# A change to a kernel

A Trainium2 kernel in Tile. Each change is traced through the code before it is run; then its result is given, and at the end why.

## The kernel

This version passes the check below. Parts that the changes do not touch are left out, as marked.

~~~python
from contextlib import ExitStack, contextmanager
import concourse.bass as bass
import concourse.tile as tile
from concourse import mybir
from concourse.masks import make_identity
from concourse._compat import with_exitstack
F32 = mybir.dt.float32
BF16 = mybir.dt.bfloat16
I32 = mybir.dt.int32
U8 = mybir.dt.uint8
F8 = mybir.dt.float8e4
F32R = mybir.dt.float32r
# ... lines 13 to 16 left out
def binary(
# ... lines 18 to 22 left out
    adj_t: bass.AP,
# ... lines 24 to 36 left out
):
    nc = tc.nc
    P = 128
    N, D = x.shape
    assert D == P
    T = -(-N // P)
    TF = N // P
    NPAD = T * P
# ... lines 45 to 48 left out
    BLK = list(zip(CUTS[:-1], CUTS[1:]))
    E0 = [(c, min(c + 512, N)) for c in range(0, N, 512)]
    TILES = [range(c // P, min(c // P + 4, T)) for c, _ in E0]
    NB = len(E0)
    CUT = 3 * 512
    NLAST = 4
    def rows(t):
        return min(P, N - t * P)
    def cols(t):
        return slice(t * P, (t + 1) * P)
    def vcols(t):
        return slice(t * P, t * P + rows(t))
    def tiles_of(b):
        return slice(TILES[b][0], TILES[b][-1] + 1)
    def spans(b):
        lo = E0[b][0]
        return slice(lo, lo + len(TILES[b]) * P)
    nc.scalar.preload_act_table_set("natural_log_exp_and_others")
    dram = ctx.enter_context(tc.tile_pool(name="dram", bufs=1, space=bass.MemoryType.DRAM))
    const = ctx.enter_context(tc.tile_pool(name="const", bufs=1))
    big = ctx.enter_context(tc.tile_pool(name="big", bufs=1))
# ... lines 70 to 92 left out
    def load(name, shape, src, queue):
        t = const.tile(shape, F32, name=name)
        queue.dma_start(t, src)
        return t
    def vectors(name, vs, queue):
        row = const.tile([len(vs), P], F32, name=name + "_r")
        for i, v in enumerate(vs):
            queue.dma_start(row[i : i + 1, :], v.rearrange("(o p) -> o p", o=1))
# ... lines 101 to 123 left out
    row_b = big.tile([P, NPAD], F32, name="row_b")
# ... lines 125 to 133 left out
    def layernorm(b, dst, factor=None):
# ... lines 135 to 142 left out
        for q, t in enumerate(TILES[b]):
# ... lines 144 to 162 left out
    odd = const.tile([P, T], F32, name="odd")
    nc.gpsimd.memset(odd, 0.0)
# ... lines 165 to 172 left out
    def fill(src, t):
        a = stream.tile([P, N], F32, tag="a", name="a")
        if rows(t) < P:
            nc.gpsimd.memset(a, 0.0)
        nc.sync.dma_start(a[: rows(t), :], src[t * P : t * P + rows(t), :])
        return a
    def convert(t, a):
        return nc.scalar.activation(adjt8[: rows(t), t, :], a[: rows(t), :], AF.Sign, saturate=False)
# ... lines 181 to 183 left out
    AFTER = {4 + 2 * i: t for i, t in enumerate(EARLY)}
    SUMMED = [t for t in range(T - 2) if t % 2 == 0]
    @contextmanager
    def in_order():
# ... lines 188 to 192 left out
        for k, ins in enumerate(traced):
# ... lines 194 to 204 left out
    with ExitStack() as s0:
# ... lines 206 to 217 left out
        ahead_a = {t: fill(adj_t, t) for t in FIRST_T}
        for b in range(NB):
# ... lines 220 to 228 left out
            nc.scalar.activation(row_b[:, spans(b)], p[:, :w], AF.Exp, scale=0.8)
            for half in range(0, len(TILES[b]), 2):
                p = acc_bank(2 + done % 2)
                done += 1
                ts = slice(TILES[b][half], TILES[b][half] + 2)
                pv = p[:, : 2 * (P + 2)].rearrange("p (t w) -> p t w", w=P + 2)
                for q in range(2):
                    nc.tensor.matmul(pv[:, q, :], hT[:, cols(half + q)], w0_ext, start=True, stop=True)
# ... lines 237 to 247 left out
        accs = [acc_bank(b) for b in range(NB)]
# ... lines 249 to 269 left out
        for t in range(T):
            a = fill(adj, t)
            taus[t] = []
            for h, (h0, h1) in enumerate(((0, CUT), (CUT, N))):
                tau = edge.tile([P, h1 - h0], F32, tag=f"tau{h}", name=f"tau{h}")
                taus[t].append(tau)
                nc.vector.scalar_tensor_tensor(
                    tau, row_b[:, h0:h1], sg[:, t : t + 1], a[:, h0:h1], ALU.max, ALU.mult
                )
                if t == SUMMED[0]:
                    nc.vector.tensor_scalar_mul(acc_d[:, h0:h1], tau, es[:, t : t + 1])
                elif t in SUMMED:
                    nc.vector.scalar_tensor_tensor(
                        acc_d[:, h0:h1], tau, es[:, t : t + 1], acc_d[:, h0:h1], ALU.mult, ALU.add
                    )
                if t < T - 2:
                    for b in range(3 * h, 3 * h + 3):
                        numerators(hw[:, t, :], taus[t], b, t == 0, False)
                if t not in SUMMED:
                    den_sums(esw[:, t], tau, h, t == T - 1 and h == 1)
                if t == SUMMED[-1] + 1:
                    den_sums(one_hot, acc_d, h)
            a8 = l0.tile([P, N], F8, tag="a8", name="a8", bufs=2)
            tc.keep_in_program_order(
                nc.scalar.activation(a8, a, AF.Sign, accum_out=deg[:, t : t + 1], saturate=False)
            )
            nc.gpsimd.dma_start(adj8_d[cols(t), :], a8)
            if t in AFTER:
                u = AFTER[t]
                convert(u, fill(adj_t, u))
            if t == 6:
                w1_sb = load("w1_sb", [P, P], w1, nc.sync)
                wn_sb = load("wn_sb", [P, P], w_n, nc.sync)
                wc_sb = load("wc_sb", [P, P], w_c, nc.sync)
                w3_sb = load("w3_sb", [P, P], w3, nc.sync)
            if t == 8:
                a3s = vectors("a3s", (a3[0, :P], a3[0, P:]), nc.sync)
                vecs = vectors("vecs", (b_n, b_c, gamma, beta), nc.sync)
            if t == 10:
                wn_t = transposed("wn_t", wn_sb)
                wc_t = transposed("wc_t", wc_sb)
                w3_ext = with_scores("w3_ext", w3_sb, transposed("w3_t", w3_sb), a3s)
    streaming.close()
# ... lines 313 to 320 stand in the diff
    def halves(hi, lo, src, b):
        ts = tiles_of(b)
        n = len(TILES[b])
        nc.vector.tensor_copy(hi[:, ts, :], src[:, :n, :])
        nc.vector.tensor_sub(lo[:, ts, :], src[:, :n, :], hi[:, ts, :].bitcast(F32))
    def ln_stats(b):
        ts = tiles_of(b)
        for t in TILES[b]:
            nc.vector.bn_stats(st[:, t, :], xs[:, t, :])
        for t in TILES[b]:
            nc.vector.bn_aggr(mv[:, t, :], st[:, t, :])
        inv_sqrt(rstd[:, ts], mv[:, ts, 1], 1e-5)
    def ln_scale(b, factor=None):
        ts = tiles_of(b)
        if factor is not None:
            nc.vector.tensor_mul(rstd[:, ts], rstd[:, ts], factor[:, ts])
        nc.vector.scalar_tensor_tensor(shift[:, ts], mv[:, ts, 0], -1.0, rstd[:, ts], ALU.mult, ALU.mult)
    def ln_apply(b, dst):
        for q, t in enumerate(TILES[b]):
            nc.scalar.activation(
                dst[:, q, :], xs[:, t, :], AF.Relu, bias=shift[:, t : t + 1], scale=rstd[:, t : t + 1]
            )
    def rounded(src, lo, hi, eng):
        m = cast.tile([P, 2048], F32R, tag="m", name="m")
        if eng is nc.scalar:
            nc.scalar.copy(m[:, : hi - lo], src[:, lo:hi])
        else:
            nc.vector.tensor_copy(m[:, : hi - lo], src[:, lo:hi])
        return m
    def to_row(b, acc, eng):
        lo, hi = E0[b]
        (nc.scalar.copy if eng is nc.scalar else nc.vector.tensor_copy)(row_b[:, lo:hi], acc[:, : hi - lo])
    PASSES = ([0, 1, 2, 3], [4, 5])
    first_p, second_p = PASSES
    PHASES = [first_p, second_p, first_p, second_p]
    SLOTS = 4 * T
    width = [sum(E0[b][1] - E0[b][0] for b in p) / 512 for p in PHASES]
    TICK = [sum(width[: k // T]) * T + width[k // T] * (k % T) for k in range(SLOTS)]
    due = [[] for _ in range(SLOTS)]
    def put(tick, f, *args):
        k = max(k for k in range(SLOTS) if TICK[k] <= tick or k == 0)
        due[k].append((tick, len(due[k]), f, args))
# ... lines 363 to 368 left out
    den_sb = edge.tile([66, 512], F32, tag="den_sb", name="den_sb", bufs=1)
    rden = small.tile([P, 4, 2, 3], F32, tag="rden", name="rden", bufs=1)
    st2 = small.tile([P, NB, 6], F32, tag="st2", name="st2", bufs=1)
    tot = small.tile([P, 8], F32, tag="tot", name="tot", bufs=1)
    zs, y0 = {}, {}
    def turn0(b):
        zs[b] = p = bank()
        turned_flat(p, row_b[:, spans(b)], b)
    def add0(b):
        p = zs.pop(b)
        for q, t in enumerate(TILES[b]):
            r = rows(t)
            nc.vector.scalar_tensor_tensor(
                xs[:r, t, :], p[:r, cols(q)], rden[:r, q, b // 3, b % 3 : b % 3 + 1], xs[:r, t, :], ALU.mult, ALU.add
            )
    def norm0(b):
        ln_scale(b, dis)
        y0[b] = normed()
        ln_apply(b, y0[b])
    def halves0(b):
        halves(y_hi, y_lo, y0.pop(b), b)
    def ahead(t):
        late[t] = fill(adj_t, t)
    def degrees():
        nc.vector.scalar_tensor_tensor(rdeg, deg, 0.0, deg, ALU.is_equal, ALU.add)
        nc.vector.reciprocal(rdeg, rdeg)
        p = bank()
        nc.tensor.transpose(p[:T, :P], rdeg, ident)
        nc.vector.tensor_copy(rdeg_t, p[:T, :P])
        nc.sync.dma_start(rdeg_d.rearrange("(t p) -> t p", p=P), rdeg_t)
        nc.vector.tensor_add(bias, vecs[:, 0:1], vecs[:, 1:2])
    tiles_m = {}
    groups = {}
    WIDE = 16
    def load_group(base, g):
        a = stream.tile([P, N], F32, tag="a", name="a")
        k = WIDE if base else 4
        end = N if base else E0[first_p[-1]][1]
        w = end - base if base else N
        v = a.bitcast(F8)[:, : k * w].rearrange("p (q i) -> p q i", q=k)
        n = min(k, T - k * g)
        o = 0 if base else base
        nc.sync.dma_start(
            v[:, :n, o : o + end - base],
            adj8_d[k * g * P : (k * g + n) * P, base:end].rearrange("(q p) i -> p q i", p=P),
        )
        for q in range(n):
            groups[base, k * g + q] = v[:, q, o : o + end - base]
# ... lines 417 to 423 stand in the diff
            by_act = t % 3 == 2
        else:
            by_act = t % 3 == 0
        return nc.scalar if by_act else nc.vector
    def prepare(k):
        if k >= SLOTS:
            return
        phase, t = divmod(k, T)
        base, end = E0[PHASES[phase][0]][0], E0[PHASES[phase][-1]][1]
        if phase < 2:
            tiles_m[k] = rounded(adjt8[:, t, :], base, end, cast_engine(k))
        else:
            tiles_m[k] = rounded(groups[base, t], 0, end - base, cast_engine(k))
    def add_own(k):
        phase, t = divmod(k, T)
        if phase > 1:
            return
        base, end = E0[PHASES[phase][0]][0], E0[PHASES[phase][-1]][1]
        own = vcols(t)
        if base <= own.start < end:
            r = rows(t)
            o = slice(own.start - base, own.stop - base)
            m = tiles_m[k]
            nc.vector.tensor_add(m[:r, o], m[:r, o].bitcast(F32), ident[:r, :r])
    sums_of = {}
    def add_products(k, blocks, pop=True):
        phase, t = divmod(k, T)
        parts = (y_hi, y_lo) if phase < 2 else (h2_hi, h2_lo)
        base = E0[PHASES[phase][0]][0]
        if (phase, blocks[0]) not in sums_of:
            for b in blocks:
                sums_of[phase, b] = acc_bank(b)
        for b in blocks:
            lo, hi = E0[b]
            for i, part in enumerate(parts):
                nc.tensor.matmul(
                    sums_of[phase, b][:, : hi - lo],
                    part[:, t, :],
                    tiles_m[k][:, lo - base : hi - base],
# ... lines 463 to 465 left out
    def weigh1(b):
        zs[b] = p = bank()
        for q in range(len(TILES[b])):
            nc.tensor.matmul(
                p[:, cols(q)], row_b[:, spans(b)][:, cols(q)], w1_sb, start=True, stop=True
            )
    def relu1(b):
        p = zs.pop(b)
        y0[b] = o = lay.tile([P, 4, P], F32, tag="o", name="o", bufs=1)
        for q, t in enumerate(TILES[b]):
            r = rows(t)
            nc.scalar.activation(o[:r, q, :], p[:r, cols(q)], AF.Relu, scale=dis[:r, t : t + 1])
    def add1(b):
        o = y0.pop(b)
        n = len(TILES[b])
        f = [t for t in TILES[b] if t < TF]
        full = slice(f[0], f[-1] + 1)
        nc.vector.tensor_add(xs[:, full, :], xs[:, full, :], o[:, : len(f), :])
        if len(f) < n:
            nc.vector.tensor_add(xs[:TAIL, TF, :], xs[:TAIL, TF, :], o[:TAIL, n - 1, :])
    def norm1(b):
        ln_scale(b)
        h2[b] = normed()
        ln_apply(b, h2[b])
    def halves1(b):
        halves(h2_hi, h2_lo, h2[b], b)
    def turn1(b):
        zs[b] = p = bank()
        turned(p, h2.pop(b), b)
    def copy1(b):
        p = zs.pop(b)
        w = len(TILES[b]) * P
        y0[b] = hT = lay.tile([P, 512], F32, tag="hT", name="hT2")
        nc.scalar.copy(hT[:, :w], p[:, :w])
    def centre1(b):
        lo, hi = E0[b]
        zs[b] = p = bank()
        nc.tensor.matmul(p[:, : hi - lo], wc_t, y0.pop(b)[:, : hi - lo], start=True, stop=True)
    def bias1(b):
        lo, hi = E0[b]
        nc.scalar.activation(row_b[:, lo:hi], zs.pop(b)[:, : hi - lo], AF.Identity, bias=bias)
    def mean2(b):
        lo, hi = E0[b]
        w = hi - lo
        agg = lay.tile([P, 512], F32, tag="hT", name="agg")
        phase = 2 if b in first_p else 3
        nc.vector.tensor_mul(agg[:, :w], sums_of[phase, b][:, :w], rdeg_row[0][:, lo:hi])
        zs[b] = p = bank()
        nc.tensor.matmul(p[:, :w], wn_t, agg[:, :w], start=True, stop=True)
    def add2(b):
        lo, hi = E0[b]
# ... lines 517 to 522 stand in the diff
        nc.sync.dma_start(rdeg_row[0], rdeg_d[:N].partition_broadcast(P))
    def store_t(g):
        n = min(4, TF - 4 * g)
        nc.sync.dma_start(
            adjt8_d[4 * g * P : (4 * g + n) * P, :].rearrange("(q p) i -> p q i", p=P),
            adjt8[:, 4 * g : 4 * g + n, :].bitcast(U8),
        )
# ... lines 530 to 539 stand in the diff
        def last_numerators(b):
            for t in (T - 2, T - 1):
                numerators(hw_last[:, t - T + 2, :], taus[t], b, False, t == T - 1)
        last_numerators(0)
        for g in range(3):
            nc.vector.tensor_copy(den_sb[32 * g : 32 * g + 2, :], den[32 * g : 32 * g + 2, :])
        to_row(0, accs[0], nc.scalar)
        last_numerators(1)
        dent = bank()
        for q in range(4):
            nc.tensor.transpose(dent[:, q * 66 : (q + 1) * 66], den_sb[:, cols(q)], ident[:66, :66])
        dent_v = dent[:, : 4 * 66].rearrange("p (q r) -> p q r", r=66)
        for g in range(3):
            nc.vector.reciprocal(rden[:, :, :, g], dent_v[:, :, 32 * g : 32 * g + 2])
        turn0(0)
        to_row(1, accs[1], nc.scalar)
        add0(0)
        ln_stats(0)
        last_numerators(2)
        prepare(1)
        convert(LATE[0], late[LATE[0]])
        ahead(LATE[3])
        turn0(1)
        add0(1)
# ... lines 564 to 569 stand in the diff
        halves0(0)
        last_numerators(5)
        convert(LATE[1], late[LATE[1]])
        ahead(LATE[4])
        to_row(4, accs[4], nc.vector)
        to_row(5, accs[5], nc.vector)
        edge_pool.__exit__(None, None, None)
        lay_pool = tc.tile_pool(name="lay", bufs=2, side="right", reuse_waits="tile")
        lay = lay_pool.__enter__()
        h2_hi = lay.tile([P, T, P], F32R, tag="h2_hi", name="h2_hi", bufs=1)
        h2_lo = lay.tile([P, T, P], F32R, tag="h2_lo", name="h2_lo", bufs=1)
        put(0, norm0, 1)
        put(4, halves0, 1)
        for b in range(2, NB):
            o = 16 * b - 28
            put(o, turn0, b)
            put(o, add0, b)
            put(o + 4, ln_stats, b)
            put(o + 8, norm0, b)
            put(o + 16, halves0, b)
        for i, t in enumerate(LATE[2:]):
            put(2 + 8 * i, lambda t: convert(t, late[t]), t)
            if i + 5 < len(LATE):
                put(2 + 8 * i, ahead, LATE[i + 5])
        put(56, degrees)
        b_tick, l2_tick, l2b_tick = TICK[T], TICK[2 * T], TICK[3 * T]
        for b in range(NB):
            eng = nc.vector if b % 2 else nc.scalar
            put(b_tick - 0.1 if b in first_p else l2_tick - 0.1, lambda b, e: to_row(b, sums_of[b // 4, b], e), b, eng)
            o = b_tick + 3 + 14 * b
            for after, f in (
                (0, weigh1), (1, relu1), (6, add1), (7.5, ln_stats), (13, norm1), (17, halves1),
                (17, turn1), (18, copy1), (20, centre1), (22, bias1),
            ):
                put(o + after, f, b)
        put(b_tick + 2, load_group, 0, 0)
        put(b_tick + 4, load_group, 0, 1)
# ... lines 607 to 625 stand in the diff
            for _, _, f, args in sorted(due[k], key=lambda d: d[:2]):
                f(*args)
        for b in second_p:
            for k in range(SLOTS - NTAIL2, SLOTS):
                add_products(k, [b])
            mean2(b)
# ... lines 632 to 637 stand in the diff
    inv_sqrt(tot[:, 4:5], tot[:, 1:2], 1e-5)
    nc.vector.tensor_mul(tot[:, 5:6], vecs[:, 2:3], tot[:, 4:5])
    nc.vector.scalar_tensor_tensor(tot[:, 2:3], tot[:, 0:1], -1.0, tot[:, 5:6], ALU.mult, ALU.mult)
    nc.vector.tensor_add(tot[:, 6:7], tot[:, 2:3], vecs[:, 3:4])
    CH = P - 4
    NC = T
    NE = T
    NS = 2 * NE
    NW = NC - 1
    NV = 5
    FAR_DOWN = float(1 << 16)
    xw_d = dram.tile([NPAD, D], F32, name="xw_d")
    pre_d = dram.tile([4 * NC, N], F32R, name="pre_d")
    ctwo_d = dram.tile([NS * P], F32, name="ctwo_d")
    const3 = ctx.enter_context(tc.tile_pool(name="const3", bufs=1, side="right"))
    def iota(name, shape, pattern, mult, base=0):
        o = const3.tile(shape, F32, name=name)
        nc.gpsimd.iota(o, pattern, base=base, channel_multiplier=mult, allow_small_or_imprecise_dtypes=True)
        return o
    def const_op(name, shape, op, *args, dtype=F32):
        o = const3.tile(shape, dtype, name=name)
        op(o, *args)
        return o
    node = iota("node", [P, T], [[P, T]], 1)
    by_ch = iota("by_ch", [P, NC + 1], [[CH, NC + 1]], 0)
    lane = iota("lane", [P, P], [[1, P]], 0)
    part = iota("part", [P, 1], [[0, 1]], 1)
    others = iota("others", [P, T], [[P, T]], -1, base=P - 1)
    nc.vector.tensor_scalar_add(others[:, TF:], others[:, TF:], float(TAIL - P))
    ts_ = nc.vector.tensor_scalar
    valid = const_op("valid", [P, T], ts_, node, float(N), None, ALU.is_lt)
    far = const_op("far", [P, T], ts_, valid, -1.0, 3.0e4, ALU.add, ALU.mult)
    lane_b = const_op("lane_b", [P, P], nc.vector.tensor_copy, lane, dtype=BF16)
    ones_b = const3.tile([P, P], BF16, name="ones_b")
    nc.vector.memset(ones_b, 1.0)
    before = const_op("before", [P, P], ts_, lane, part, None, ALU.is_gt, dtype=BF16)
    b_of = const3.tile([P, 1], F32, name="b_of")
    v_of = const3.tile([P, 1], F32, name="v_of")
    ge_v = const_op("ge_v", [P, NV], ts_, by_ch[:, :NV], float(NC) / CH, None, ALU.mult)
# ... lines 677 to 679 left out
    is_b = const_op("is_b", [P, NC], ts_, lane[:, :NC], b_of, None, ALU.is_equal)
# ... lines 681 to 688 left out
    for i in range(3):
# ... lines 690 to 692 left out
        ts_(hit, lane[:, 1 : 2 * NW + 1], row_of, None, ALU.is_equal)
# ... lines 694 to 696 left out
    for o, m in ((0, is_lo), (1, is_hi)):
        ts_(m, part, float(CH + o), None, ALU.is_equal)
        two = const_op(f"two{o}", [P, 1], ts_, part, float(CH + 2 + o), None, ALU.is_equal)
# ... lines 700 to 705 left out
    pick_b = const3.tile([P, NB, NB], BF16, name="pick_b")
    nc.vector.memset(pick_b, 0.0)
    for b in range(NB):
        nc.vector.memset(pick_b[:, b, b : b + 1], 1.0)
    none_b = const3.tile([P, NB], BF16, name="none_b")
    nc.vector.memset(none_b, 0.0)
    plan = ctx.enter_context(tc.tile_pool(name="plan", bufs=1, side="right", reuse_waits="tile"))
    xw_i = plan.tile([P, NE], I32, name="xw_i")
    row_i = plan.tile([P, NS], I32, name="row_i")
    pre_i = plan.tile([P, NS], I32, name="pre_i")
    sig = plan.tile([P, NE], F32, name="sig")
    c_two = plan.tile([P, NE, 2], F32, name="c_two")
# ... lines 718 to 742 left out
    nc.tensor.matmul(rk[:NB, :], none_b, ones_b[:, None, :].to_broadcast([P, 4, P]), start=True, stop=False)
    def diagonal(b):
        for q, t in enumerate(TILES[b]):
            r = rows(t)
            own = tabs.tile([P, P], BF16, tag="own", name="own", bufs=4)
            nc.vector.scalar_tensor_tensor(
                own[:r, :r], row_b[:r, vcols(t)], r_of[:r, t : t + 1], before[:r, :r], ALU.is_ge, ALU.mult,
                accum_out=tied[:r, t : t + 1],
            )
            nc.tensor.matmul(
                rk[:NB, q * P : q * P + r], pick_b[:r, b, :], own[:r, :r], start=False, stop=(t == T - 1)
            )
    def ranks(b):
        for t in TILES[b]:
            if not t:
                continue
            r = rows(t)
            bits = tabs.tile([P, N], BF16, tag="bits", name="bits", bufs=3)
            if t > 5:
                ts_(bits[:r, : t * P], row_b[:r, : t * P], r_of[:r, t : t + 1], None, ALU.is_gt)
                junk = tabs.tile([P, N], BF16, tag="junk", name="junk", bufs=1)
                nc.scalar.activation(
                    junk[:r, : t * P], bits[:r, : t * P], AF.Identity, accum_out=rowsum[:r, t : t + 1]
                )
            else:
                ts_(
                    bits[:r, : t * P], row_b[:r, : t * P], r_of[:r, t : t + 1], None, ALU.is_gt, ALU.add,
                    accum_out=rowsum[:r, t : t + 1],
                )
            for k in range(NB):
                x0, x1 = E0[k][0], min(E0[k][1], t * P)
                if x1 > x0:
                    nc.tensor.matmul(rk[:NB, : x1 - x0], pick_b[:r, k, :], bits[:r, x0:x1], start=False, stop=False)
        diagonal(b)
    h3s, xws3 = {}, {}
    def refresh(b):
# ... lines 779 to 784 left out
        nc.scalar.activation(z[:, : hi - lo], row_b[:, lo:hi], AF.Relu, bias=tot[:, 6:7], scale=tot[:, 5:6])
# ... lines 786 to 798 left out
    def project(b):
# ... lines 800 to 802 left out
        turned(p, h3s.pop(b), b)
# ... lines 804 to 806 left out
        for half in range(0, n, 2):
            p = bank()
            us = slice(ts.start + half, ts.start + half + 2)
            pv = p[:, : 2 * (P + 2)].rearrange("p (t w) -> p t w", w=P + 2)
            for q in range(2):
                nc.tensor.matmul(pv[:, q, :], hT[:, cols(half + q)], w3_ext, start=True, stop=True)
# ... lines 813 to 815 left out
            for q in range(2):
                t = us.start + q
                nc.scalar.mul(xw[:, half + q, :], pv[:, q, :P], c_scale[:, t : t + 1])
# ... lines 819 to 831 left out
        nc.scalar.copy(row_b[:, spans(b)], p[:, : n * P])
    tc.keep_in_program_order(nc.scalar.preload_act_table_set("natural_log_exp_and_others"))
    refresh(0)
    for b in range(NB):
        if b + 1 < NB:
# ... lines 837 to 840 left out
    ranks(NB - 1)
    rank_pool.__exit__(None, None, None)
    merge = prep.enter_context(tc.tile_pool(name="merge", bufs=1, side="right", reuse_waits="tile"))
    def pieces(name, x, n):
        out = []
        for i in range(n):
            h = tab.tile([P, T], BF16, name=f"{name}{i}")
            nc.vector.tensor_copy(h, x)
            out.append(h)
# ... lines 850 to 865 left out
    nc.vector.tensor_copy(rk_sb[:NB], rk[:NB])
    p = bank()
    for q in range(4):
        nc.tensor.transpose(p[:, q * 8 : q * 8 + NB], rk_sb[:NB, cols(q)], ident[:NB, :NB])
# ... lines 870 to 889 left out
    at_edge = tt("at_edge", [P, T, NC], over(rank, NC), along(by_ch[:, :NC], NC), ALU.is_equal, tag="w3")
# ... lines 891 to 897 left out
    SUMB = [acc_bank(b) for b in range(NB)]
# ... lines 899 to 927 left out
    for t in range(8):
        sums(t, range(NB))
# ... lines 930 to 946 left out
    nc.vector.scalar_tensor_tensor(head, d_idx, 0.0, donor, ALU.is_equal, ALU.mult)
    d_all = tt("d_all", [P, 1], d_key[:, NC - 1 :], d_over[:, NC - 1 :], ALU.add)
    none = tt("none", [P, 1], d_idx[:, NC - 1 :], donor[:, NC - 1 :], ALU.add)
    nc.vector.scalar_tensor_tensor(d_all, none, 0.0, d_all, ALU.is_equal, ALU.subtract)
# ... lines 951 to 963 left out
    def column(name, values, test=None):
        o, v = row(name, 1), row(name + "_v")
        if test is None:
            nc.vector.scalar_tensor_tensor(v[:KB], values[:KB], 1.0, is_b[:KB], ALU.mult, ALU.mult, accum_out=o[:KB])
        else:
            nc.vector.scalar_tensor_tensor(
                v[:KB], key[:KB], test[:KB], values[:KB], ALU.is_lt, ALU.mult, accum_out=o[:KB]
# ... lines 971 to 982 left out
    for i, m in enumerate((ones, by_row, by_own)):
# ... lines 984 to 998 left out
    ts_(early[:NC], lane[:NC, :NE], order_c[:NC], n_own_c[:NC], ALU.is_ge, ALU.mult)
    p = bank()
    nc.tensor.matmul(p[:, :NE], ones[:NC], early[:NC], start=True, stop=True)
    at_e = row("at_e")
    nc.vector.scalar_tensor_tensor(at_e, lane[:, :NE], float(P), p[:, :NE], ALU.mult, ALU.subtract)
# ... lines 1004 to 1008 left out
    sel = tab.tile([P, NE, 2], F32, name="sel")
    ts_(sel[:KB, :, 1], lane[:KB, 1 : NE + 1], order_c[:KB], None, ALU.is_equal)
# ... lines 1011 to 1021 left out
    chunk = tab.tile([P, NE, 2], F32, name="chunk")
# ... lines 1023 to 1029 left out
    at = row("at", T)
    nc.vector.tensor_reduce(at, place, AX.X, ALU.add)
    past = tt("past", [P, T, NC], over(at, NC), along(row_at, NC), ALU.is_ge, tag="w3")
# ... lines 1033 to 1035 left out
    nc.vector.tensor_add(pos, pos, at)
    ts_(at, at, 0.0, FAR_DOWN, ALU.is_lt, ALU.mult)
    nc.vector.tensor_add(pos, pos, at)
# ... lines 1039 to 1048 left out
    def lanes_of(name, slot):
        o = tab.tile([P, T, P], BF16, name=name)
        for t in range(T):
            ts_(o[:, t, :], lane_b, slot[:, t : t + 1], None, ALU.is_equal)
        return o
    def spread(name, onehot, values):
        o = tab.tile([P, T, len(values), NC], BF16, name=name)
        for i, v in enumerate(values):
# ... lines 1057 to 1075 left out
    for t in range(8, T - NTAIL):
        sums(t, range(NB))
    ohst = tt("ohst", [P, T, NE], over(step, NE), along(lane[:, :NE], NE), ALU.is_equal, BF16)
# ... lines 1079 to 1091 left out
    second = tt("second", [P, NE], chunk[:, :, 1], c_chunk, ALU.is_equal)
    gone = tt("gone", [P, NE], c_tab, second, ALU.mult)
# ... lines 1094 to 1100 left out
    ts_(empty, c_chunk, 0.0, float(N), ALU.is_equal, ALU.mult)
    node_f = tt("node_f", [P, NE], jt[:, 3 * NC : 4 * NC], jt[:, 4 * NC : 5 * NC], ALU.add)
# ... lines 1103 to 1116 left out
    for i, pair in enumerate(pairs):
# ... lines 1118 to 1120 left out
        for h, b in enumerate(pair):
# ... lines 1122 to 1133 left out
        for o, part_sb in ((0, pre_hi), (2 * NC, pre_lo)):
            for h, queue in enumerate((nc.sync, nc.scalar)):
                x0 = h * HALF + lo
                queue.dma_start(
                    pre_d[o : o + 2 * NC, x0 : x0 + w].bitcast(F32), part_sb[64 * h : 64 * h + 2 * NC, lo:hi]
                )
    nc.scalar.activation(row_b[:, :N], row_b[:, :N], AF.Exp, scale=-0.99)
    prep.close()
    gstack.close()
    pin = tc.keep_in_program_order
# ... lines 1144 to 1151 left out
    nc.vector.scalar_tensor_tensor(scale, deg, 0.0, r_exp, ALU.not_equal, ALU.mult)
    cast = ctx.enter_context(tc.tile_pool(name="wide", bufs=3, side="right", reuse_waits="tile"))
    slot = ctx.enter_context(tc.tile_pool(name="slot", bufs=1, reuse_waits="tile"))
# ... lines 1155 to 1189 left out
            z, lower = density_tiles()
            for q in range(2):
                exponents(s0 + q, p[:, s0 * P :], z, lower, q)
            densities(s0, z, lower)
    c_rows = {}
    def fetch_c(s0):
        c_rows[s0] = p = steps.tile([P, 2 * P], F32, tag="c_row", name="c_row", bufs=3)
        nc.sync.dma_start(p, ctwo_d[s0 * P : (s0 + 2) * P].partition_broadcast(P))
    rows8, rows_r, xws = {}, {}, {}
    def fetch(q):
        g = plan.tile([P, N], U8, tag="g8", name="g8", bufs=6)
        pin(gather(g[:CH], adjt8_d[:, :], row_i[:CH, q : q + 1]))
        rows8[q] = g
    def fetch_pre(q):
        r = rows_r[q] = steps.tile([P, N], F32R, tag="r", name="r", bufs=4)
        pin(gather(r[CH:, :], pre_d[:, :], pre_i[: P - CH, q : q + 1]))
    def fetch_xw(s):
        w = xws[s] = last.tile([P, P], F32, tag="xw", name="xw", bufs=5)
        pin(gather(w, xw_d[:, :], xw_i[:, s : s + 1]))
    def widen(q):
        g = rows8.pop(q).bitcast(F8)
        ins = nc.vector.tensor_copy(rows_r[q][:CH], g[:CH])
        tc.keep_in_program_order(ins)
    ys_acc = [acc_bank(b) for b in range(NB)]
    waiting = {}
    def spread_value(s, b):
        lo, hi = E0[b]
        m = nc.tensor.matmul(
            ys_acc[b][:, : hi - lo], xws[s], waiting[s][:, lo:hi], start=(s == 0), stop=(s == NE - 1)
        )
        tc.keep_in_program_order(m)
    for q in range(6):
        fetch(q)
    for q in range(4):
        fetch_pre(q)
    for s in range(2):
        fetch_xw(s)
    for q in range(2):
        widen(q)
# ... lines 1229 to 1246 stand in the diff
    def weigh(s, lo, hi):
        if s not in waiting:
            waiting[s] = last.tile([P, N], F32, tag="e", name="e", bufs=3)
        pin(
            nc.vector.scalar_tensor_tensor(
                waiting[s][:, lo:hi], row_b[:, lo:hi], sig[:, s : s + 1], lns[s][:, lo:hi], ALU.max, ALU.mult
            )
        )
    for s in range(NE):
        coming = FIRST + 2 * s
        if coming + 4 < NS:
            fetch_c(coming + 4)
        if coming < NS:
            z, lower = density_tiles()
        if s + 2 < NE:
            fetch_xw(s + 2)
        for q in (2 * s + 2, 2 * s + 3):
            if q < NS:
                widen(q)
        lns[s] = steps.tile([P, N], F32, tag="ln", name="ln", bufs=2)
        for b, (lo, hi) in enumerate(E0):
            num = bank()
            for i in range(4):
                d, a = dense[2 * s + i // 2][i % 2], rows_r[2 * s + i // 2]
                pin(nc.tensor.matmul(num[:, : hi - lo], d, a[:, lo:hi], start=(i == 0), stop=(i == 3)))
            pin(nc.scalar.activation(lns[s][:, lo:hi], num[:, : hi - lo], AF.Ln, bias=tiny))
            if b == 0 and s:
                invert(s - 1, CUT, N)
                weigh(s - 1, CUT, N)
            if coming < NS and 1 <= b <= 2:
                exponents(coming + b - 1, c_rows[coming], z, lower, b - 1)
            if b == 2:
# ... lines 1279 to 1292 stand in the diff
                invert(s, 1024, CUT)
                weigh(s, 0, CUT)
            if s > 1:
                spread_value(s - 2, b)
        for q in (2 * s + 4, 2 * s + 5):
            if q < NS:
                fetch_pre(q)
        for q in (2 * s + 6, 2 * s + 7):
            if q < NS:
                fetch(q)
        if s >= NE - 3:
            for t in range(2 * (s - NE + 3), 2 * (s - NE + 4)):
                soon[t] = plan.tile([P, N], U8, tag="g8", name="a8", bufs=6)
                pin(nc.scalar.dma_start(soon[t], adjt8_d[cols(t), :]))
    for lo, hi in E0[3:]:
        invert(NE - 1, lo, hi)
        weigh(NE - 1, lo, hi)
    for b in range(NB):
        spread_value(NE - 2, b)
    lp.close()
    a8 = {}
    fin = ctx.enter_context(tc.tile_pool(name="fin", bufs=1, reuse_waits="tile"))
    f_hi = fin.tile([P, T, D], F32R, name="f_hi")
    f_lo = fin.tile([P, T, D], F32R, name="f_lo")
    work = ctx.enter_context(tc.tile_pool(name="fwork", bufs=2, reuse_waits="tile"))
    proof = ctx.enter_context(tc.tile_pool(name="proof", bufs=1, reuse_waits="tile"))
    n_soon = len(soon)
    for t0 in range(n_soon, T, 4):
        n = min(4, TF - t0)
        a8[t0] = fin.tile([P, 4, N], F8, name=f"a8_{t0}")
        nc.sync.dma_start(
            a8[t0][:, :n, :].bitcast(U8), adjt8_d[t0 * P : (t0 + n) * P, :].rearrange("(q p) i -> p q i", p=P)
        )
    assert n < 4
    nc.gpsimd.memset(a8[t0][:, n, :].bitcast(I32), 0)
    nc.sync.dma_start(a8[t0][:TAIL, n, :].bitcast(U8), adjt8_d[TF * P :, :])
    ready, held = {}, {}
    def rows_of(t):
        if t in soon:
            return soon[t].bitcast(F8)
        q = (t - n_soon) % 4
        return a8[t - q][:, q, :]
    def copied(b, acc, eng):
        held[b] = yT = work.tile([P, 512], F32, tag="yT", name="yT")
        w = E0[b][1] - E0[b][0]
        if w % P:
            nc.gpsimd.memset(yT[:, w:], 0.0)
        (nc.scalar.copy if eng is nc.scalar else nc.vector.tensor_copy)(yT[:, :w], acc[:, :w])
    def turn3(b):
        yT, held[b] = held[b], bank()
        turned_flat(held[b], yT, b)
    def scaled(b):
        n = len(TILES[b])
        y = work.tile([P, 4, P], F32, tag="h2", name="y")
        nc.vector.tensor_tensor(
            y[:, :n, :],
            held.pop(b)[:, : n * P].rearrange("p (t d) -> p t d", d=P),
            scale[:, tiles_of(b), None].to_broadcast([P, n, P]),
            ALU.mult,
        )
        halves(f_hi, f_lo, y, b)
    def add3(b):
        p = held.pop(b)
        t0 = TILES[b][0]
        f = len([t for t in TILES[b] if t < TF])
        nc.vector.tensor_add(
            xs[:, t0 : t0 + f, :].rearrange("p t d -> p (t d)"),
            xs[:, t0 : t0 + f, :].rearrange("p t d -> p (t d)"),
            p[:, : f * P],
        )
        nc.sync.dma_start(
            out[t0 * P : (t0 + f) * P, :].rearrange("(t p) d -> p t d", p=P), xs[:, t0 : t0 + f, :]
        )
        if f < len(TILES[b]):
            nc.vector.tensor_add(xs[:TAIL, TF, :], xs[:TAIL, TF, :], p[:TAIL, cols(f)])
            nc.sync.dma_start(out[TF * P :, :], xs[:TAIL, TF, :])
    def prepare3(k):
        if k >= 2 * T:
# ... lines 1371 to 1377 stand in the diff
        base = E0[PASSES[k // T][0]][0]
        for b in blocks:
            lo, hi = E0[b]
            for i, half in enumerate((f_hi, f_lo)):
                nc.tensor.matmul(
                    accs[b][:, : hi - lo],
                    half[:, t, :],
                    ready[k][:, lo - base : hi - base],
                    start=t == 0 and i == 0,
                    stop=t == T - 1 and i == 1,
# ... lines 1388 to 1405 stand in the diff
            stages.setdefault(T + 4 + 4 * b, []).append(lambda b=b: add3(b))
        for k in range(2 * T):
            prepare3(k + 2)
            if k in (0, T):
                for b in PASSES[k // T]:
# ... lines 1411 to 1420 stand in the diff
        for b in second_p:
            for k in range(2 * T - NTAIL3, 2 * T):
                add_tile(accs, k, [b])
            copied(b, accs[b], nc.vector if b % 2 else nc.scalar)
            if b > second_p[0]:
                turn3(b - 1)
                add3(b - 1)
        turn3(b)
        add3(b)
    odd_all = small.tile([P, 1], F32, tag="odd_all", name="odd_all")
    nc.vector.tensor_reduce(odd_all, odd, AX.X, ALU.add)
    p = bank()
    nc.tensor.matmul(p[:1, :1], odd_all, ones[:, 0:1], start=True, stop=True)
    ts_(flag, p[:1, :1], 0.0, None, ALU.is_gt)
@with_exitstack
def general(
    ctx: ExitStack,
    tc: tile.TileContext,
    x: bass.AP,
    adj: bass.AP,
    adj_t: bass.AP,
    w0: bass.AP,
    att_src: bass.AP,
    att_dst: bass.AP,
    w1: bass.AP,
    w_n: bass.AP,
    b_n: bass.AP,
    w_c: bass.AP,
    b_c: bass.AP,
    gamma: bass.AP,
    beta: bass.AP,
    w3: bass.AP,
    a3: bass.AP,
    out: bass.AP,
):
    nc = tc.nc
    P = 128
    N, D = x.shape
    T = -(-N // P)
    TF = N // P
    NPAD = T * P
# ... lines 1462 to 1464 left out
    NB = len(E0)
    def rows(t):
        return min(P, N - t * P)
# ... lines 1468 to 1476 left out
    def accumulators():
        return [ps_acc.tile([P, 512], F32, tag=f"acc{b}", name=f"acc{b}") for b in range(NB)]
# ... lines 1479 to 1492 left out
    hT, yT, row_a, row_b = (wide("g_" + n) for n in ("hT", "yT", "row_a", "row_b"))
    for w in (yT, row_a, row_b):
# ... lines 1495 to 1501 left out
    def vectors(name, vs):
        row = keep.tile([len(vs), P], F32, name=name + "_r")
        for i, v in enumerate(vs):
# ... lines 1505 to 1568 left out
    def fetch(src, t):
        a = rot.tile([P, N], F32, tag="a", name="a")
        nc.sync.dma_start(a[: rows(t), :], src[t * P : t * P + rows(t), :])
        return a
    def product(moving, stationary):
        accs = accumulators()
        for t in range(T):
            m, r = moving(t), rows(t)
            for b, (lo, hi) in enumerate(E0):
# ... lines 1578 to 1581 left out
    def kept(dst, accs):
        for b, (lo, hi) in enumerate(E0):
# ... lines 1584 to 1595 left out
    def tau(t, squared):
        a, r = fetch(adj, t), rows(t)
        e = rot.tile([P, N], F32, tag="e", name="e", bufs=1)
        if squared:
            nc.scalar.activation(e[:r], a[:r], AF.Identity, accum_out=deg[:r, t : t + 1])
# ... lines 1601 to 1606 left out
    kept(row_b, product(lambda t: tau(t, False), lambda t: ones))
    nc.vector.reciprocal(row_b[:, :N], row_b[:, :N])
    nc.vector.tensor_mul(yT[:, :N], yT[:, :N], row_b[:, :N])
    for t in range(T):
        r = rows(t)
# ... lines 1612 to 1619 left out
    def plus_one(t):
        a, r = fetch(adj_t, t), rows(t)
# ... lines 1622 to 1625 left out
    for t in range(T):
        r = rows(t)
# ... lines 1628 to 1634 left out
    nc.vector.scalar_tensor_tensor(rdeg, deg, 0.0, deg, ALU.is_equal, ALU.add)
# ... lines 1636 to 1643 left out
    st2 = keep.tile([P, NB, 6], F32, name="g_st2")
    for b, (lo, hi) in enumerate(E0):
# ... lines 1646 to 1648 left out
        nc.scalar.activation(row_b[:, lo:hi], p[:, : hi - lo], AF.Identity, bias=bias)
        nc.vector.bn_stats(st2[:, b, :], row_b[:, lo:hi])
# ... lines 1651 to 1656 left out
    nc.scalar.activation(yT[:, :N], row_b[:, :N], AF.Relu, bias=tot[:, 6:7], scale=tot[:, 5:6])
    for t in range(T):
        r = rows(t)
# ... lines 1660 to 1664 left out
    score_row(row_b, w3_ext, 1)
    nc.vector.memset(yT, 0.0)
    for s in range(T):
        r = rows(s)
        def density(k):
            d = rot.tile([P, P], F32, tag="d", name="d", bufs=4)
            exp_slope(d, row_a[:, cols(s)], hs[:, k, P + 1 : P + 2], 0.01, rows(k))
            return d
        accs = product(lambda k: fetch(adj_t, k), density)
        e = rot.tile([P, N], F32, tag="e", name="e", bufs=1)
        exp_slope(e, row_b[:, :N], hs[:, s, P : P + 1], 0.01, P)
        for b, (lo, hi) in enumerate(E0):
            w = hi - lo
            v = rot.tile([P, 512], F32, tag="v", name="v")
            nc.vector.tensor_scalar(v[:, :w], accs[b][:, :w], 0.0, None, ALU.not_equal)
# ... lines 1680 to 1690 left out
    kept(yT, product(lambda t: fetch(adj_t, t), lambda t: hn[:, t, :]))
    for t in range(T):
        r = rows(t)
# ... lines 1694 to 1697 left out
def kernel_body(tc, *args):
    nc = tc.nc
    with tc.tile_pool(name="verdict", bufs=1) as verdict:
# ... lines 1701 to 1705 left out
_INS = [
    "x", "adj", "adj_t", "L0_gnn_weight", "L0_gnn_att_src", "L0_gnn_att_dst", "L1_gnn_weight", "L2_gnn_W_n",
# ... lines 1708 to 1710 left out
def kernel(**inputs):
# ... lines 1712 to 1717 left out
    inputs = dict(inputs, adj_t=_np.asarray(inputs["adj"]).T)
    arrays, args = {}, []
    for name in _INS:
        a = _np.ascontiguousarray(inputs[name])
        arrays[f"in_{name}_dram"] = a
        args.append(nc.dram_tensor(f"in_{name}_dram", a.shape, _mybir.dt.from_np(a.dtype), kind="ExternalInput").ap())
    for i, (shape, dtype) in enumerate(_OUTS):
        dt = _mybir.dt.from_np(_np.dtype(dtype))
        args.append(nc.dram_tensor(f"out_{i}_dram", shape, dt, kind="ExternalOutput").ap())
# ... lines 1727 to 1731 left out
~~~

## The check

Each version is built for the chip and then run in the instruction-level simulator with its race detector on. The run must end, and the outputs must be finite and agree with the reference within bounds. A version can fail by a data race, a semaphore race, a deadlock, NaN or inf, wrong values, a read of memory that it has not written, or a refusal by the build. The simulator fills memory that was never written with NaN and refuses most reads of bytes that still belong to an earlier tile. Tile gives a tile its slot at its first write; tiles of one tag take their slots in the order in which the code first writes them, while other ready work may be reordered; a deadlock over slots is found when the kernel is built.

## Change 1, to the kernel above

~~~diff
--- before.py
+++ after.py
@@ -313,8 +313,8 @@
     stream = mid.enter_context(tc.tile_pool(name="stream2", bufs=3, reuse_waits="tile"))
     late = {t: None for t in LATE}
     ys = mid.enter_context(tc.tile_pool(name="ys", bufs=1, reuse_waits="tile"))
-    y_hi = ys.tile([P, T, P], F32R, name="y_hi")
-    y_lo = ys.tile([P, T, P], F32R, name="y_lo")
+    y_hi = ys.tile([P, T, P], F32R, tag="y_hi", name="y_hi")
+    y_lo = ys.tile([P, T, P], F32R, tag="y_lo", name="y_lo")
     cast = mid.enter_context(tc.tile_pool(name="cast", bufs=3, reuse_waits="tile"))
     def normed():
         return cast.tile([P, 4, P], F32, tag="y", name="y", bufs=2)
@@ -417,7 +417,7 @@
     def cast_engine(k):
         phase, t = divmod(k, T)
         if phase == 0:
-            by_act = k < 2 or (k > 15 and k % 2 == 0)
+            by_act = k < 2 or k in (8, 12) or (k > 15 and k % 2 == 0)
         elif phase == 3:
             by_act = t % 3 != 2
         elif phase == 1:
@@ -517,6 +517,20 @@
         w = hi - lo
         nc.vector.tensor_add(row_b[:, lo:hi], row_b[:, lo:hi], zs.pop(b)[:, :w])
         nc.vector.bn_stats(st2[:, b, :], row_b[:, lo:hi])
+    unchecked = list(range(T))
+    proofs = []
+    def fetch_check(pool, tag, queue):
+        t = unchecked.pop(0)
+        a = pool.tile([P, N], F32, tag=tag, name="chk")
+        r = rows(t)
+        proofs.append(
+            lambda: nc.vector.scalar_tensor_tensor(
+                a[:r], a[:r], 1.0, a[:r], ALU.is_equal, ALU.not_equal, accum_out=odd[:r, t : t + 1]
+            )
+        )
+        return queue.dma_start(a[:r, :], adj_t[t * P : t * P + r, :])
+    def check():
+        return proofs.pop(0)()
     rdeg_row = []
     def load_rdeg():
         rdeg_row.append(stream.tile([P, N], F32, tag="a", name="rdeg_row"))
@@ -530,10 +544,10 @@
         if 4 * g + n == TF:
             nc.sync.dma_start(adjt8_d[TF * P :, :], adjt8[:TAIL, TF, :].bitcast(U8))
     with in_order():
+        nc.gpsimd.memset(den_sb, 0.0)
+        nc.gpsimd.memset(row_b[:, N:], 0.0)
         nc.vector.tensor_scalar_add(deg1, deg, 1.0)
         inv_sqrt(dis, deg1, 1e-8)
-        nc.gpsimd.memset(den_sb, 0.0)
-        nc.gpsimd.memset(row_b[:, N:], 0.0)
         for t in LATE[:3]:
             ahead(t)
         prepare(0)
@@ -564,6 +578,8 @@
         last_numerators(3)
         to_row(2, accs[2], nc.scalar)
         norm0(0)
+        add_own(0)
+        add_own(1)
         ln_stats(1)
         last_numerators(4)
         to_row(3, accs[3], nc.scalar)
@@ -607,19 +623,19 @@
         put(b_tick + 6, load_rdeg)
         for g in range(2, 6):
             put(l2_tick + 16 * (g - 1) - 8, load_group, 0, g)
-        for g in range(6):
-            put(l2_tick + 10 + 10 * g, store_t, g)
         put(l2_tick + 4 * 18, load_group, E0[second_p[0]][0], 0)
         put(l2_tick + 4 * 20, load_group, E0[second_p[0]][0], 1)
+        at = [24, 44, 62, 71, 80, 89, 100]
+        for i, o in enumerate(at):
+            put(l2_tick + (at[i - 2] + 0.5 if i > 1 else 2 + 4 * i), fetch_check, ys, ("y_hi", "y_lo")[i % 2], nc.sync)
+            put(l2_tick + o, check)
         for b in first_p:
             put(l2b_tick + 1 + 6 * b, mean2, b)
             put(l2b_tick + 5 + 6 * b, add2, b)
         NTAIL2 = 3
         for k in range(SLOTS):
             prepare(k + 2)
-            if k + 1 < SLOTS:
-                if k == 0:
-                    add_own(0)
+            if 0 < k < SLOTS - 1:
                 add_own(k + 1)
             if k < SLOTS - NTAIL2:
                 add_products(k, PHASES[k // T])
@@ -632,6 +648,8 @@
             if b != second_p[0]:
                 add2(second_p[0])
         add2(second_p[-1])
+    for g in range(-(-T // 4)):
+        store_t(g)
     lay_pool.__exit__(None, None, None)
     mid.close()
     nc.vector.bn_aggr(tot[:, 0:2], st2)
@@ -1229,18 +1247,6 @@
     first_densities()
     for s in range(2):
         fetch_c(FIRST + 2 * s)
-    unchecked = list(range(T))
-    def check(t, a):
-        r = rows(t)
-        return nc.vector.scalar_tensor_tensor(
-            a[:r], a[:r], 1.0, a[:r], ALU.is_equal, ALU.not_equal, accum_out=odd[:r, t : t + 1]
-        )
-    proofs = []
-    def fetch_check(pool, queue):
-        t = unchecked.pop(0)
-        a = pool.tile([P, N], F32, tag="slot", name="chk")
-        proofs.append(lambda: check(t, a))
-        return queue.dma_start(a[: rows(t), :], adj_t[t * P : t * P + rows(t), :])
     lns, soon = {}, {}
     def invert(s, lo, hi):
         pin(nc.scalar.activation(lns[s][:, lo:hi], lns[s][:, lo:hi], AF.Exp, scale=-1.0))
@@ -1279,14 +1285,9 @@
                 if coming < NS:
                     densities(coming, z, lower)
                 if s % 2 and s < NE - 1:
-                    pin(proofs.pop(0)())
-            if b == 2 and s % 2 == 0 and s < NE - 2:
-                pin(fetch_check(slot, nc.scalar))
-            if b == 2 and s == NE - 3:
-                pin(fetch_check(slot, nc.sync))
-            if b == 5 and s >= NE - 2:
-                pin(proofs.pop(0)())
-                pin(fetch_check(slot, nc.sync))
+                    pin(check())
+            if b == 2 and s % 2 == 0:
+                pin(fetch_check(slot, "slot", nc.scalar))
             if b == 3:
                 invert(s, 0, 1024)
             if b == 4:
@@ -1371,7 +1372,7 @@
             return
         half, t = divmod(k, T)
         blocks = PASSES[half]
-        by_act = k % 2 if k < 2 or half else k % 6
+        by_act = k % 2
         ready[k] = rounded(rows_of(t), E0[blocks[0]][0], E0[blocks[-1]][1], nc.scalar if by_act else nc.vector)
     def add_tile(accs, k, blocks):
         t = k % T
@@ -1388,18 +1389,22 @@
                 )
     NTAIL3 = 3
     with in_order():
-        fetch_check(proof, nc.sync)
+        fetch_check(proof, "slot", nc.sync)
+        nc.gpsimd.memset(row_b[:, N:], 0.0)
         prepare3(0)
         prepare3(1)
-        for b in range(NB + 1):
-            if b < NB:
-                spread_value(NE - 1, b)
-                copied(b, ys_acc[b], nc.vector if b % 2 else nc.scalar)
-            if b:
-                turn3(b - 1)
-                scaled(b - 1)
+        for b in range(NB):
+            spread_value(NE - 1, b)
+            to_row(b, ys_acc[b], nc.scalar)
+            held[b] = row_b[:, spans(b)]
+            if b in (2, 4):
+                turn3(b // 2 - 1)
+                scaled(b // 2 - 1)
         accs = {}
         stages = {}
+        for b in range(2, NB):
+            stages.setdefault(4 * b - 7, []).append(lambda b=b: turn3(b))
+            stages.setdefault(4 * b - 6, []).append(lambda b=b: scaled(b))
         for b in first_p:
             stages.setdefault(T + 1 + 4 * b, []).append(lambda b=b: copied(b, accs[b], nc.scalar if b % 2 else nc.vector))
             stages.setdefault(T + 3 + 4 * b, []).append(lambda b=b: turn3(b))
@@ -1411,10 +1416,10 @@
                     accs[b] = acc_bank(b)
             if k < 2 * T - NTAIL3:
                 add_tile(accs, k, PASSES[k // T])
-            if 2 < k < T and k % 2 and proofs:
-                proofs.pop(0)()
+            if 2 < k < T and k % 3 == 2 and proofs:
+                check()
                 if unchecked:
-                    fetch_check(proof if len(unchecked) % 2 else slot, nc.sync)
+                    fetch_check(slot if k % 2 else proof, "slot", nc.sync)
             for f in stages.pop(k, ()):
                 f()
         assert not proofs and not unchecked and not stages
~~~

### Trace

1. The hunks, in order.
- y_hi and y_lo gain explicit tags in `ys` (bufs=1).
- `cast_engine` sends k = 8 and 12 to ScalarE.
- `fetch_check`, `check`, `unchecked` and `proofs` move up, and `fetch_check` takes a tag.
- Two gpsimd memsets move ahead of `deg1`.
- `add_own(0)` and `add_own(1)` move ahead of the slot loop.
- The scheduled `store_t` calls go, and seven check pairs are scheduled in `ys`.
- `store_t` runs after the block.
- The old definitions go, and the checks in the s loop change.
- `prepare3` alternates engines.
- The tail uses `row_b` as staging for the ys sums, and turn3/scaled of blocks 2..5 move into `stages`.
- The final checks run at k % 3 == 2.

2. Sizes. Six 512-column blocks bound T to 21..24. `CH = P - 4` with `NC = T` chunks, together with `assert n < 4`, fits T = 22, TF = 21. The exact N is not printed. N about 2708 (TAIL 20) is used below; the slot argument holds for any N <= 22*128.

3. Do the chk tiles fit the y_hi slot? y_hi is 22*128*4 = 11264 bytes per partition, and chk is N*4, about 10832. The tag takes the larger, so `ys` does not grow. Dtypes differ (F32R against F32), but chk is touched only by its DMA and VectorE.

4. Is y_hi still read when chk 0 lands? `parts = (y_hi, y_lo) if phase < 2`, so the last reader is `add_products` at k = 2T-1 = 43. The first fetch has tick l2_tick+2. TICK[44] = l2_tick and TICK[45] = l2_tick+4, so it falls in due[44], after the products of slot 44. The y_lo fetch at l2_tick+6 falls in due[45]. Every reader of the old tiles is traced earlier, and the new first write waits for their release. No later `halves0` exists: block 5 has o = 52 and halves0 at 68, well below l2_tick of about 116.

5. The seven pairs. Fetches 0 and 1 at 2 and 6; check at 24 pops proof 0; fetch 2 at 24.5 (y_hi); check at 44 pops 1; fetch 3 at 44.5 (y_lo); check 62 pops 2, fetch 4 at 62.5; check 71 pops 3, fetch 5 at 71.5; check 80 pops 4, fetch 6 at 80.5; checks 89 and 100 pop 5 and 6. Ticks 24 and 24.5 share k = 50, and `sorted(due[k], key=lambda d: d[:2])` puts the check first. Tick 100 lies in phase 3, 12/1.29 giving slot 9, before the end at 22. Each slot reuse follows its own reader in program order. Could sync deadlock? The DMA waits only on earlier instructions (matmuls of k <= 43, or an earlier check), so every edge points backwards, and `load_group` behind it only sits later.

6. `add_own`. Before, slot 0 did own 0 and own 1, and slot k did k+1. Now 0 and 1 come after `norm0(0)`, and `if 0 < k < SLOTS - 1: add_own(k + 1)` covers 2..87. Are tiles_m[0] and [1] there? `prepare(0)` stands near the start of the block and `prepare(1)` after `last_numerators(2)`; both precede. Neither is doubled. The first product follows at k = 0.

7. `k in (8, 12)` selects `nc.scalar.copy` from adjt8 into m. ScalarE reads and writes SBUF legally, and float8 to F32R is the same cast as for k = 0. Slot 8 reuses the m buffer of k = 5, whose products are traced at slot 5, before `prepare(8)` at slot 6.

8. The memsets of den_sb and `row_b[:, N:]` now precede the ops on deg1 and dis, which share no bytes. `to_row` writes up to N only, so the zero tail survives until `turn0(5)`.

9. `store_t`: range(-(-22 // 4)) = 6. g = 5 gives n = min(4, 1) = 1, and 20 + 1 == TF fires the tail store. Coverage equals the old range(6). It is traced before `lay_pool.__exit__` and `mid.close()`, so adjt8 is live whichever pool owns it. Nothing printed rewrites adjt8 in between (`add_own` writes m). The readers, `gather(..., adjt8_d...)`, the `soon` DMAs and the loads of the a8 tiles, come later. The Trainium skill's DMA page says that only the completion semaphore orders a read behind a write; adjt8_d appears as a tracked operand in both accesses, and Tile adds that wait. Its tile() line is left out.

10. The s loop. Seven fetched and seven checked leave proofs empty. Fetches at s = 0, 2, ..., 20: 11. Checks at s = 1, 3, ..., 19: 10. Each fetch into the single "slot" buffer follows the check of the previous one; s = 20 follows s = 19. One proof remains. `slot` is opened on ctx before the loop and `lp.close()` leaves it alone. `pin(check())` receives an instruction, since `check` returns the popped call's result.

11. The final checks. After `fetch_check(proof, "slot", ...)` 19 are fetched, 3 unchecked, 2 proofs. k = 5: pops slot's, fetches into slot (odd). k = 8: pops proof's, fetches into proof. k = 11: pops slot's, fetches the last into slot. k = 14 and 17 pop the last two. k = 20 finds none. Does the assert hold? 2 + 3 = 5 pops, and both lists are empty.

12. `row_b` as staging. Its last prior readers are `weigh(NE - 1, ...)`, traced before `lp.close()`. `to_row` writes `row_b[:, lo:hi]` afterwards, so WAR edges apply. `held[5] = row_b[:, 2560:2816]` includes columns past N; were they written? `nc.gpsimd.memset(row_b[:, N:], 0.0)` precedes. Exp touched only `[:, :N]`. `turned_flat` takes the same AP form in `turn0`.

13. Are f_hi tiles ready? Blocks 0 and 1 (tiles 0..7) are scaled at b = 2 and 4. Block 2: turn3 at k = 1, scaled at 2, needed at 8. Block 3: 5 and 6, needed at 12. Block 4: 9 and 10, needed at 16. Block 5: 13 and 14, needed at 20. New stage keys end at 14, while the other printed ones start at T+1, so all are popped. At k = 0 `acc_bank(0..3)` reuses banks of ys_acc, whose readers `to_row` are all traced. One turning bank is held from turn3 to scaled, with no other `bank()` between in the printed lines.

14. `prepare3` with `k % 2`: both engines are legal for float8 to F32R, and the m buffers rotate over three as before.

15. Names: `at` is reassigned later as a tile, but the ticks were already passed by value.

16. Weighing. No fault was found. The riskiest new access is chk 0 written over y_hi's slot; it is closed by `parts = (y_hi, y_lo) if phase < 2 else (h2_hi, h2_lo)` together with its place in due[44]. The residue is in the left-out lines of `in_order`, `bank` and the pool stacks. The forecast is a pass.

Verdict before the run: it passes the check (chance of passing: 87 in 100).

### Result

The version passed the check.

## Why change 1 passed

A near version deadlocked:

~~~text
DeadlockException: Deadlock detected!
Tile yT_5430 (needed by I-5431, InstMemset from kernel.py::1340) is waiting for a slot of tag 'yT' (without tag= or offset=, a tile's tag is its name) of pool 'fwork' (bufs=2); all of that tag's slots are held by yT_5415, yT_5418.
Tile chk_5507 (needed by I-5508, InstDMACopy from kernel.py::531) is waiting for a slot of tag 'slot' of pool 'slot' (bufs=1); all of that tag's slots are held by chk_5271.
If the tiles on a line above must be live at the same time, raise bufs= for their tag or give some of them another tag.
  line 1730, in kernel: with _tile.TileContext(nc) as tc:
~~~

From that version to this one:

~~~diff
--- before.py
+++ after.py
@@ -1391,9 +1391,11 @@
     with in_order():
         fetch_check(proof, "slot", nc.sync)
+        nc.gpsimd.memset(row_b[:, N:], 0.0)
         prepare3(0)
         prepare3(1)
         for b in range(NB):
             spread_value(NE - 1, b)
-            copied(b, ys_acc[b], nc.scalar)
+            to_row(b, ys_acc[b], nc.scalar)
+            held[b] = row_b[:, spans(b)]
             if b in (2, 4):
                 turn3(b // 2 - 1)
~~~

The risky place is the staging of the six ys sums. In the near version, `copied` takes a yT tile from a tag with bufs=2, first written in code order. The loop calls only `turn3(0)` and `turn3(1)`. Blocks 2 and 3 are turned at k = 1 and k = 5 (`4 * b - 7`).

Block 5's copy needs a third live tile. Its first write is the memset under `if w % P`, so I-5431 waits for a slot held by yT_5415 and yT_5418, likely blocks 3 and 4. Block 3's slot is freed only by `turn3(3)` at k = 5, behind `add_tile` for k = 3. That needs `prepare3(3)`, which `by_act = k % 2` puts on ScalarE, behind block 5's ScalarE copy. With each engine's order kept by `in_order`, the wait closes on itself. The chk_5507 wait for chk_5271 is likely downstream.

`to_row(b, ys_acc[b], nc.scalar)` with `held[b] = row_b[:, spans(b)]` gives every block its own columns, so no copy waits for a turn. `nc.gpsimd.memset(row_b[:, N:], 0.0)` keeps the padded tail zero. The slot rule comes from the message and the statement on Tile under "The check"; the cycle is read from the code, and the body of `in_order` is left out.

The trace in hindsight. The forecast was right, but the deciding risk was not tested. Step 12 examined `row_b` for WAR order and the zero tail; step 13 placed the turns of blocks 2 and 3 at k = 1 and 5. Neither asked whether ScalarE's six stagings could wait for those late turns, which is what the near version deadlocked on. 

Recounted: 7 + 11 + 1 = 19 fetches, 3 more in the stages, 22 in all. T = 22 is an assumption, since N is not printed. Steps 9 and 16 lean on left-out lines (the adjt8_d tile, `in_order`, `bank`, the pool stacks). The pass settles these doubts for the simulator; on the chip, not run.

To carry over. When consumers of staged tiles are moved later into an ordered loop, count the tiles live at once against `bufs`, and follow whether the waiting copy stands ahead, on its own engine, of work that the freeing consumer needs.
